# A change to a kernel

A Trainium2 kernel in raw Bass. Each change is traced through the code before it is run; then its result is given, and at the end why.

## The inputs

From the reference program:

~~~python
kernel_name = 'mk_macaron_d1_jaxref_r8_57b42b'
~~~

The reference program's inputs, by name, type and shape:

~~~text
L0_attn_x: float32 [32, 256, 128]
L0_attn_W_qk: float32 [128, 256]
L0_attn_b_qk: float32 [256]
L0_attn_W_v: float32 [128, 256]
L0_attn_b_v: float32 [256]
L0_attn_W_g: float32 [128, 256]
L0_attn_b_g: float32 [256]
L0_attn_W_o: float32 [256, 128]
L0_attn_b_o: float32 [128]
L0_ffn_Wfc_s: float32 [128, 512]
L0_ffn_bfc_s: float32 [512]
L0_ffn_Wproj_s: float32 [512, 128]
L0_ffn_bproj_s: float32 [128]
L0_ffn_Wr: float32 [128, 8]
L0_ffn_Wfc: float32 [8, 128, 512]
L0_ffn_bfc: float32 [8, 512]
L0_ffn_Wproj: float32 [8, 512, 128]
L0_ffn_bproj: float32 [8, 128]
~~~

## The kernel

This version passes the check below. Parts that the changes do not touch are left out, as marked.

~~~python
from contextlib import ExitStack
import numpy as np
import concourse.bass as bass
from concourse import mybir
F32 = mybir.dt.float32
F32R = mybir.dt.float32r
U32 = mybir.dt.uint32
I32 = mybir.dt.int32
ALU = mybir.AluOpType
ACT = mybir.ActivationFunctionType
AX = mybir.AxisListType
ds = bass.ds
P = 128
SEQ = 256
HEADS, KD, VD = 16, 8, 16
VB = HEADS * VD
HID = 512
NE = 8
EX = NE + 1
JOB = 512
SUB = JOB // P
CH = HID // P
TOKENS = 32 * SEQ
MOST = TOKENS // JOB
HALF_JOBS = MOST + NE - 1
JOBS = 2 * HALF_JOBS
LN_EPS = 1e-5
RMS_EPS = float(np.finfo(np.float32).eps)
DENOM_LO, DENOM_HI = 1.0, 50000.0
UP_RING, G_RING = 3, 16
PAIRS = HEADS // 2
QT = 4
S_RING, M_RING, A_RING, F_RING = 2, 3, 3, 2
ROUTE = 15
CAUSAL = 3 * P
C_ID, C_BEFORE, C_IOTA = 0, P, 2 * P
C_QLOW, C_KLOW = C_IOTA + NE, C_IOTA + NE + 1
C_LOWER = C_KLOW + 1
C_FULL = C_LOWER + NE * NE
C_JOB = C_FULL + MOST
C_SAME = C_JOB + HALF_JOBS
C_END = C_SAME + 2 * P
def ffn_phase(nc, m, name, load, store):
    tiles = m["tokens"] // JOB
    blocks = m["tokens"] // P
    all_jobs = tiles + JOBS
    middle = tiles + HALF_JOBS
    ctx = ExitStack()
    with ctx:
        def sb(n, shape, dt=F32):
            return ctx.enter_context(nc.sbuf_tensor(f"{name}_{n}", shape, dt))
        def pb(n, cols=512):
            return ctx.enter_context(nc.psum_tensor(f"{name}_{n}", [P, cols], F32))
        def sem(n):
            return ctx.enter_context(nc.semaphore(f"{name}_{n}"))
        x, w_hi, w_lo, const = m["x"], m["w_hi"], m["w_lo"], m["const"]
        ident, before = const[:, C_ID:C_ID + P], const[:, C_BEFORE:C_BEFORE + P]
        same_half = const[:, C_SAME:C_SAME + P]
        wr, biases = sb("wr", [P, NE]), sb("biases", [P, EX, CH + 1])
# ... lines 60 to 65 left out
        carrier = sb("carrier", [P, 1])
# ... lines 67 to 69 left out
        number, total = sb("number", [P, blocks]), sb("total", [P, 2 * NE])
        logits = sb("logits", [P, blocks, NE])
        chosen = sb("chosen", [P, NE, 2 * blocks])
        counts = sb("counts", [P, NE])
        ones = sb("ones", [P, P])
        passed = sb("passed", [P, 2 * NE, MOST])
        jobs_of, start, end, start_slot = (sb(n, [P, 2 * NE]) for n in ("jobs_of", "start", "end", "start_slot"))
        pairs = sb("pairs", [P, 2, NE, NE])
        ended, expert = sb("ended", [P, 2, HALF_JOBS, NE]), sb("expert", [P, JOBS])
        table = sb("table", [P, JOBS], I32)
        slot_f = sb("slot_f", [P, 2 * blocks])
        slot = sb("slot", [P, 2 * blocks], U32)
        xj = xf[1][:].rearrange("p (j c) -> p j c", j=SUB)
        x_hi, x_lo = sb("x_hi", [P, JOB], F32R), sb("x_lo", [P, JOB], F32R)
        h = [sb(f"h{i}", [P, 2 * JOB]) for i in range(4)]
        h_hi = [sb(f"h_hi{i}", [P, 2 * JOB], F32R) for i in range(2)]
        h_lo = [sb(f"h_lo{i}", [P, 2 * JOB], F32R) for i in range(2)]
        w_up = [sb(f"w_up{i}", [P, 2, HID], F32R) for i in range(2)]
        w_down = sb("w_down", [P, 2, HID], F32R)
        equal, key = (h[1][:, i * JOB:(i + 1) * JOB].rearrange("p (n e) -> p n e", e=NE) for i in range(2))
        counts_wide, slot_part = (h[i][:].rearrange("p (e c) -> p e c", e=NE) for i in range(2))
        bias_up, bias_down = [sb(f"bias_up{i}", [P, CH]) for i in range(2)], sb("bias_down", [P, 1])
        y_sb, y_rows = xf[0], sb("y_rows", [P, SUB, P])
        gathered_at = [h[i // 8][:, (i % 8) * P:(i % 8 + 1) * P] for i in range(G_RING)]
        stage = [h[i][:] for i in range(4)]
# ... lines 95 to 104 left out
        route, gap_done, egap_done, gate_step = sem("route"), sem("gap_done"), sem("egap_done"), sem("gate_step")
        counted, placed, totalled = sem("counted"), sem("placed"), sem("totalled")
        table_done, slots_done = sem("table_done"), sem("slots_done")
        x_loaded, x_turned, x_hi_done, x_lo_done = sem("x_loaded"), sem("x_turned"), sem("x_hi_done"), sem("x_lo_done")
        up_ready, down_ready = sem("up_ready"), sem("down_ready")
        up_done, gelu_done, hi_done, lo_done = sem("up_done"), sem("gelu_done"), sem("hi_done"), sem("lo_done")
        down_half, y_taken, y_turned = sem("down_half"), sem("y_taken"), sem("y_turned")
        rows_done, y_stored, x_updated = sem("rows_done"), sem("y_stored"), sem("x_updated")
# ... lines 113 to 117 left out
        STATS = 2 * SUB
        block = ctx.enter_context(nc.Block())
        def first(t):
            return isinstance(t, int) and t == 0
        def rows_of(dram, t, half):
            return dram[half][:, ds(SUB * t - SUB * (tiles + half * HALF_JOBS), SUB), :]
        @block.sync
        def _(sp):
            if load:
                sp.dma_start(x[:, 0:2 * SUB, :], m["x_dram"][:, 0:2 * SUB, :]).then_inc(loaded_x[0], 16)
                sp.dma_start(const[:], m["const_dram"]).then_inc(loaded_const, 16)
            for dst, src in ((wr[:], m["wr_dram"]), (biases[:], m["bias_dram"])):
                sp.dma_start(dst, src).then_inc(loaded_small, 16)
            if load:
                sp.dma_start(x[:, 2 * SUB:6 * SUB, :], m["x_dram"][:, 2 * SUB:6 * SUB, :]).then_inc(loaded_x[1], 16)
                for e in range(EX):
                    if e >= 4:
                        sp.wait_ge(w_lo_done, e - 3)
                    up, down = m["w_dram"][e]
                    sp.dma_start(stage[e % 4][:, 0:HID], up).then_inc(loaded_w[e], 16)
                    sp.dma_start(stage[e % 4][:, HID:].rearrange("p (c n) -> p c n", c=CH), down)\
                      .then_inc(loaded_w[e], 16)
                    if e == 1:
                        sp.dma_start(x[:, 6 * SUB:, :], m["x_dram"][:, 6 * SUB:, :]).then_inc(loaded_x[2], 16)
                sp.wait_ge(preset, 2)
                for t in range(JOBS):
                    at = SUB * (t % HALF_JOBS)
                    sp.dma_start(m["x_slots"][t // HALF_JOBS][:, at:at + SUB, :], y_rows[:]).then_inc(cleared, 16)
            def load_job(t, half=None):
                if not first(t):
                    sp.wait_ge(x_turned, t)
                src = rows_of(m["x_slots"], t, half) if half is not None else xn[:, ds(SUB * t, SUB), :]
                sp.dma_start(xj, src).then_inc(x_loaded, 16)
            sp.wait_ge(xn_done, blocks)
            sp.wait_ge(logits_done, tiles)
            load_job(0)
            with sp.Fori(1, tiles) as t:
                load_job(t)
            sp.wait_ge(scattered[0], 16 * (before_now + blocks))
            with sp.Fori(tiles, middle) as t:
                load_job(t, 0)
            sp.wait_ge(scattered[1], 16 * (before_now + blocks))
            with sp.Fori(middle, all_jobs) as t:
                load_job(t, 1)
            sp.wait_ge(y_stored, 16 * JOBS)
            if store:
                for t in range(tiles):
                    sp.wait_ge(combined, 2 * SUB * (t + 1))
                    sp.dma_start(m["out_dram"][:, SUB * t:SUB * (t + 1), :], x[:, SUB * t:SUB * (t + 1), :])\
                      .then_inc(stored, 16)
                sp.wait_ge(stored, 16 * tiles)
        @block.tensor
        def _(pe):
# ... lines 171 to 184 left out
            def place():
                pe.wait_ge(route, ROUTE)
                for e in range(NE):
                    last = pe.matmul(t_ps[:, e:e + 1], chosen[:, e, :], ones[:, 0:1], start=True, stop=True)
                last.then_inc(counted, 1)
                pe.wait_ge(route, ROUTE + 2)
                second = const[:, C_SAME + P:C_END]
                pe.matmul(b_ps[:, 0:NE], ones[:], counts[:], start=True, stop=True)
                pe.matmul(b_ps[:, NE:2 * NE], second, counts[:], start=True, stop=True).then_inc(totalled, 1)
                for e in range(NE):
                    out = r_ps[:, e * P:(e + 1) * P]
                    pe.matmul(out, before, chosen[:, e, :], start=True, stop=False)
                    last = pe.matmul(out, counts_wide[:, e, :], same_half, start=False, stop=True)
                last.then_inc(placed, 1)
# ... lines 199 to 203 left out
            def up(t, par, routed):
                pe.wait_ge(x_lo_done, t + 1)
                if routed:
                    pe.wait_ge(up_ready, t - tiles + 1)
                parts = (w_up[par][:, 0, :], w_up[par][:, 1, :]) if routed else (w_hi[:, 0, 0:HID], w_lo[:, 0, 0:HID])
                for c in range(CH):
                    q = CH * t + c
                    if c == 0 and not first(t) or c >= UP_RING:
                        pe.wait_ge(gelu_done, q if c == 0 else q - UP_RING + 1)
                    bank = up_ps[c % UP_RING]
                    hi, lo = (part[:, c * P:(c + 1) * P] for part in parts)
                    pe.matmul(bank[:], hi, x_hi[:], start=True, stop=False)
                    pe.matmul(bank[:], hi, x_lo[:], start=False, stop=False)
                    pe.matmul(bank[:], lo, x_hi[:], start=False, stop=True).then_inc(up_done, 1)
            def down(t, routed):
                if not first(t):
                    pe.wait_ge(y_taken, t)
                if routed:
                    pe.wait_ge(down_ready, t - tiles + 1)
                parts = (w_down[:, 0, :], w_down[:, 1, :]) if routed else (w_hi[:, 0, HID:], w_lo[:, 0, HID:])
                for c in range(CH):
                    if c % 2 == 0:
                        pe.wait_ge(lo_done, 2 * t + c // 2 + 1)
                    cols = slice((c % 2) * JOB, (c % 2 + 1) * JOB)
                    hi, lo = (part[:, c * P:(c + 1) * P] for part in parts)
                    a_hi, a_lo = h_hi[c // 2][:, cols], h_lo[c // 2][:, cols]
                    pe.matmul(y_ps[:], hi, a_hi, start=(c == 0), stop=False)
                    pe.matmul(y_ps[:], hi, a_lo, start=False, stop=False)
                    last = pe.matmul(y_ps[:], lo, a_hi, start=False, stop=(c == CH - 1))
                    if c % 2:
                        last.then_inc(down_half, 1)
            def back(t, routed):
                pe.wait_ge(y_taken, t + 1)
                if not routed:
                    if not first(t):
                        pe.wait_ge(x_updated, t)
                elif isinstance(t, int) and t == tiles:
                    pe.wait_ge(x_updated, tiles)
                else:
                    pe.wait_ge(rows_done, t - tiles)
                for j in range(SUB):
                    last = pe.transpose(b_ps[:, j * P:(j + 1) * P], y_sb[:, j * P:(j + 1) * P], ident)
                last.then_inc(y_turned, 1)
            def job(t, par, routed, before=None, two_before=None, more=True):
                up(t, par, routed)
                if more:
                    turn(t + 1)
                if two_before is not None:
                    back(t - 2, two_before)
                if before is not None:
                    down(t - 1, before)
            pe.wait_ge(preset, 1)
            pe.wait_ge(loaded_small, 32)
            if load:
# ... lines 258 to 279 left out
            job(all_jobs - 2, 0, True, True, True)
            job(all_jobs - 1, 1, True, True, True, more=False)
            back(all_jobs - 2, True)
            down(all_jobs - 1, True)
            back(all_jobs - 1, True)
        @block.scalar
        def _(act):
            def route_take(t):
                act.wait_ge(xn_turned, t + 1)
                if t >= 2:
                    act.wait_ge(logits_done, t - 1)
                act.activation(xf[t % 2][:], (t_ps, b_ps)[t % 2][:], ACT.Copy).then_inc(xf_done, 1)
            def split_weights(e):
                act.wait_ge(loaded_w[e], 32)
                act.activation(w_hi[:, e, :], stage[e % 4], ACT.Copy).then_inc(w_hi_done, 1)
            def take_x(t):
                act.wait_ge(x_turned, t + 1)
                if not first(t):
                    act.wait_ge(up_done, CH * t)
                act.activation(x_hi[:], t_ps[:], ACT.Copy).then_inc(x_hi_done, 1)
            def place_down(t):
                e = act.value_load(table[0:1, ds(t - tiles, 1)], min_val=1, max_val=NE)
                for i, part in enumerate((w_hi, w_lo)):
                    act.activation(w_down[:, i, :], part[:, ds(e, 1), HID:].squeeze(1), ACT.Copy)
                act.activation(bias_down[:], biases[:, ds(e, 1), CH:CH + 1].squeeze(1), ACT.Copy).then_inc(down_ready, 1)
            def hidden(t, par, routed, down_before):
                if routed:
                    act.wait_ge(up_ready, t - tiles + 1)
                bias = bias_up[par][:] if routed else biases[:, 0, 0:CH]
                for c in range(CH):
                    if c == 0 and down_before:
                        act.wait_ge(y_taken, t - 1)
                    if c % 2 == 0 and (not isinstance(t, int) or t >= 2):
                        act.wait_ge(lo_done, 2 * t - 3 + c // 2)
                    act.wait_ge(up_done, CH * t + c + 1)
                    act.activation(h[2 * par + c // 2][:, (c % 2) * JOB:(c % 2 + 1) * JOB], up_ps[c % UP_RING][:],
                                   ACT.Gelu_apprx_tanh, bias=bias[:, c:c + 1]).then_inc(gelu_done, 1)
                    if c == 1 and down_before:
                        place_down(t - 1)
            def take_y(t, routed):
                act.wait_ge(down_half, 2 * t + 2)
                if routed:
                    act.wait_ge(down_ready, t - tiles + 1)
                if not first(t):
                    act.wait_ge(y_turned, t)
                act.activation(y_sb[:], y_ps[:], ACT.Identity,
                               bias=bias_down[:] if routed else biases[:, 0, CH:CH + 1]).then_inc(y_taken, 1)
            def take_rows(t, half):
                act.wait_ge(y_turned, t + 1)
                if not isinstance(t, int) or t > tiles:
                    act.wait_ge(y_stored, 16 * (t - tiles))
                act.activation(y_rows[:].rearrange("p j c -> p (j c)"), b_ps[:], ACT.Copy).then_inc(rows_done, 1)
                act.wait_ge(rows_done, t - tiles + 1)
                act.dma_start(rows_of(m["y_slots"], t, half), y_rows[:]).then_inc(y_stored, 16)
            def job(t, par, routed, before=False, two_before=None, turn_next=True, half=0):
                if two_before is not None:
                    take_y(t - 2, two_before)
                hidden(t, par, routed, before)
                if turn_next:
                    take_x(t + 1)
                if two_before:
                    take_rows(t - 2, half)
# ... lines 342 to 347 left out
            job(0, 0, False)
            job(1, 1, False)
            with act.Fori(1, tiles // 2) as two:
                job(2 * two, 0, False, False, False)
                job(2 * two + 1, 1, False, False, False)
            act.wait_ge(table_done, 1)
            job(tiles, 0, True, False, False)
            job(tiles + 1, 1, True, True, False)
            if load:
                act.wait_ge(cleared, 16 * JOBS)
            job(tiles + 2, 0, True, True, True)
            job(tiles + 3, 1, True, True, True)
            with act.Fori(tiles // 2 + 2, middle // 2 + 1) as two:
                job(2 * two, 0, True, True, True)
                job(2 * two + 1, 1, True, True, True)
            job(middle + 1, 0, True, True, True)
            job(middle + 2, 1, True, True, True, half=1)
            with act.Fori(middle // 2 + 2, all_jobs // 2 - 1) as two:
                job(2 * two, 0, True, True, True, half=1)
                job(2 * two + 1, 1, True, True, True, half=1)
            job(all_jobs - 2, 0, True, True, True, half=1)
            job(all_jobs - 1, 1, True, True, True, turn_next=False, half=1)
            take_y(all_jobs - 2, True)
            act.wait_ge(y_taken, all_jobs - 1)
            place_down(all_jobs - 1)
            take_rows(all_jobs - 2, 1)
            take_y(all_jobs - 1, True)
            take_rows(all_jobs - 1, 1)
        @block.vector
        def _(dve):
            def route_stats(t):
                if load:
                    dve.wait_ge(loaded_x[0 if t < 2 else 1 if t < 6 else 2], 16)
                if t >= 2:
                    dve.wait_ge(rstd_done, t - 1)
# ... lines 383 to 396 left out
            def choose():
                wide = [P, blocks, NE]
                iota = const[:, C_IOTA:C_IOTA + NE].unsqueeze(1).to_broadcast(wide)
                dve.wait_ge(logits_done, tiles)
                dve.tensor_copy(logits[:].rearrange("p n e -> p (n e)"), r_ps[:, 0:blocks * NE]).then_inc(route, 1)
                for k in range(2):
                    base = 1 + 8 * k
                    one_hot = chosen[:].rearrange("p e (h k n) -> p k h n e", h=2, k=2)[:, k]
                    dve.wait_ge(route, base)
                    dve.tensor_reduce(best[k][:], logits[:], AX.X, ALU.max).then_inc(route, 1)
                    dve.wait_ge(route, base + 1)
                    dve.tensor_tensor(equal, logits[:], best[k][:].unsqueeze(2).to_broadcast(wide), ALU.is_equal)\
                       .then_inc(route, 1)
                    dve.wait_ge(route, base + 2)
                    dve.tensor_tensor(key, equal, iota, ALU.mult).then_inc(route, 1)
                    dve.wait_ge(route, base + 3)
                    dve.tensor_reduce(number[:], key, AX.X, ALU.min).then_inc(route, 1)
                    dve.wait_ge(route, base + 4)
                    for half in range(2):
                        rows = slice(half * blocks // 2, (half + 1) * blocks // 2)
                        dve.tensor_tensor(one_hot[:, half], number[:, rows].unsqueeze(2).to_broadcast([P, blocks // 2, NE]),
                                          iota[:, rows], ALU.is_equal).then_inc(route, 1)
                    if k == 0:
                        dve.wait_ge(route, base + 6)
                        for half in range(2):
                            rows = slice(half * blocks // 2, (half + 1) * blocks // 2)
                            dve.scalar_tensor_tensor(logits[:, rows], one_hot[:, half], -1e30, logits[:, rows],
                                                     ALU.mult, ALU.add).then_inc(route, 1)
                dve.tensor_tensor(gap[:], best[1][:], best[0][:], ALU.subtract).then_inc(gap_done, 1)
            def place():
                dve.wait_ge(counted, 1)
                dve.tensor_copy(counts[:], t_ps[:, 0:NE]).then_inc(route, 1)
                dve.tensor_copy(counts_wide, t_ps[:, 0:NE].unsqueeze(2).to_broadcast([P, NE, P])).then_inc(route, 1)
                dve.wait_ge(totalled, 1)
                halves = "p (h e) -> p h e"
                base = ROUTE + 2
                dve.tensor_copy(total[:], b_ps[:, 0:2 * NE]).then_inc(route, 1)
                dve.wait_ge(route, base + 1)
                dve.tensor_tensor(total[:, 0:NE], total[:, 0:NE], total[:, NE:], ALU.subtract).then_inc(route, 1)
                dve.wait_ge(route, base + 2)
                most = [P, 2 * NE, MOST]
                dve.tensor_tensor(passed[:], total[:].unsqueeze(2).to_broadcast(most),
                                  const[:, C_FULL:C_FULL + MOST].unsqueeze(1).to_broadcast(most), ALU.is_gt).then_inc(route, 1)
                dve.wait_ge(route, base + 3)
                dve.tensor_reduce(jobs_of[:], passed[:], AX.X, ALU.add).then_inc(route, 1)
                dve.wait_ge(route, base + 4)
                lower = const[:, C_LOWER:C_LOWER + NE * NE].rearrange("p (a b) -> p a b", a=NE)
                for half in range(2):
                    dve.tensor_tensor(pairs[:, half], jobs_of[:, half * NE:(half + 1) * NE].unsqueeze(1)
                                      .to_broadcast([P, NE, NE]), lower, ALU.mult).then_inc(route, 1)
                dve.wait_ge(route, base + 6)
                dve.tensor_reduce(start[:].rearrange(halves, h=2), pairs[:], AX.X, ALU.add).then_inc(route, 1)
                dve.wait_ge(route, base + 7)
                dve.tensor_tensor(end[:], start[:], jobs_of[:], ALU.add).then_inc(route, 1)
                dve.tensor_scalar(start_slot[:], start[:], float(JOB), None, ALU.mult).then_inc(route, 1)
                dve.wait_ge(route, base + 9)
                jobs = [P, HALF_JOBS, NE]
                for half in range(2):
                    dve.tensor_tensor(ended[:, half], end[:, half * NE:(half + 1) * NE].unsqueeze(1).to_broadcast(jobs),
                                      const[:, C_JOB:C_JOB + HALF_JOBS].unsqueeze(2).to_broadcast(jobs), ALU.is_le)\
                       .then_inc(route, 1)
                dve.wait_ge(route, base + 11)
                dve.tensor_reduce(expert[:].rearrange("p (h j) -> p h j", h=2), ended[:], AX.X, ALU.add).then_inc(route, 1)
                dve.wait_ge(route, base + 12)
                dve.tensor_scalar(expert[:], expert[:], float(NE - 1), 1.0, ALU.min, ALU.add).then_inc(route, 1)
                dve.wait_ge(route, base + 13)
                dve.tensor_copy(table[:], expert[:]).then_inc(table_done, 1)
                dve.wait_ge(placed, 1)
                wide = [P, NE, blocks]
                for half in range(2):
                    cols = slice(half * blocks, (half + 1) * blocks)
                    dve.tensor_tensor(slot_part[:, :, cols], r_ps[:].rearrange("p (e c) -> p e c", e=NE)[:, :, cols],
                                      start_slot[:, half * NE:(half + 1) * NE].unsqueeze(2).to_broadcast(wide), ALU.add)\
                       .then_inc(route, 1)
                dve.wait_ge(route, base + 15)
                dve.tensor_tensor(slot_part, slot_part, chosen[:], ALU.mult).then_inc(route, 1)
                dve.wait_ge(route, base + 16)
                dve.tensor_reduce(slot_f[:], slot_part.rearrange("p e c -> p c e"), AX.X, ALU.add).then_inc(route, 1)
                dve.wait_ge(route, base + 17)
                dve.tensor_copy(slot[:], slot_f[:]).then_inc(slots_done, 1)
            def split_x(t):
                dve.wait_ge(x_hi_done, t + 1)
                dve.tensor_tensor(x_lo[:], t_ps[:], x_hi[:].bitcast(F32), ALU.subtract).then_inc(x_lo_done, 1)
            def split_h(t, par, s):
                buf = h[2 * par + s]
                dve.wait_ge(gelu_done, CH * t + 2 * s + 2)
                if not first(t):
                    dve.wait_ge(down_half, 2 * t - 1 + s)
                dve.tensor_copy(h_hi[s][:], buf[:]).then_inc(hi_done, 1)
                dve.wait_ge(hi_done, 2 * t + s + 1)
                dve.tensor_tensor(h_lo[s][:], buf[:], h_hi[s][:].bitcast(F32), ALU.subtract).then_inc(lo_done, 1)
            def place_up(t, par):
                e = dve.value_load(table[0:1, ds(t - tiles, 1)], min_val=1, max_val=NE)
                dve.wait_ge(gelu_done, CH * (t - 1))
                dve.memset(carrier[:], 0.0)
                for i, part in enumerate((w_hi, w_lo)):
                    dve.tensor_copy(w_up[par][:, i, :], part[:, ds(e, 1), 0:HID].squeeze(1))
                dve.tensor_copy(bias_up[par][:], biases[:, ds(e, 1), 0:CH].squeeze(1)).then_inc(up_ready, 1)
            def update(t):
                dve.wait_ge(y_turned, t + 1)
                rows = x[:, ds(SUB * t, SUB), :].rearrange("p j c -> p (j c)")
                dve.scalar_tensor_tensor(rows, b_ps[:], 0.5, rows, ALU.mult, ALU.add).then_inc(x_updated, 1)
            def job(t, par, updates=True, turn_next=True, routed_next=True):
                if turn_next and routed_next:
                    place_up(t + 1, 1 - par)
                if turn_next:
                    split_x(t + 1)
                if updates:
                    update(t - 2)
                split_h(t, par, 0)
                split_h(t, par, 1)
            def combine(half, k):
# ... lines 509 to 514 left out
                dve.scalar_tensor_tensor(x[:, n, :], y, gate[:, choice, n:n + 1], x[:, n, :],
                                         ALU.mult, ALU.add).then_inc(combined, 1)
            dve.memset(half_neg[:], -0.5)
            dve.memset(eps[:], LN_EPS)
# ... lines 519 to 532 left out
            choose()
            place()
            split_x(0)
            job(0, 0, updates=False, routed_next=False)
            job(1, 1, updates=False, routed_next=False)
            with dve.Fori(1, tiles // 2 - 1) as two:
                job(2 * two, 0, routed_next=False)
                job(2 * two + 1, 1, routed_next=False)
            job(tiles - 2, 0, routed_next=False)
            dve.wait_ge(table_done, 1)
            for t in range(tiles - 1, tiles + 2):
                job(t, t % 2)
            with dve.Fori(tiles // 2 + 1, all_jobs // 2 - 1) as two:
# ... lines 546 to 549 left out
            dve.wait_ge(egap_done, 1)
            dve.tensor_scalar(egap1[:], egap[:], 2.0, 2.0, ALU.mult, ALU.add).then_inc(gate_step, 1)
            dve.wait_ge(gate_step, 1)
            dve.reciprocal(gate[:, 0, :], egap1[:]).then_inc(gate_step, 1)
# ... lines 554 to 562 left out
        def _(pool):
            pool.wait_ge(preset, 1)
            for t in range(tiles):
                pool.wait_ge(stats_step, STATS * (t + 1))
                if t:
                    pool.wait_ge(rstd_done, t)
                pool.tensor_tensor(veps[:], mv[t % 2][:, :, 1], eps[:], ALU.add).then_inc(var_eps, 1)
                pool.wait_ge(var_eps, t + 1)
                if t >= 2:
                    pool.wait_ge(xn_done, SUB * (t - 1))
                pool.tensor_tensor(rstd[t % 2][:], veps[:], half_neg[:], ALU.pow).then_inc(rstd_done, 1)
            pool.wait_ge(slots_done, 1)
            pool.wait_ge(xn_done, blocks)
            if load:
                pool.wait_ge(cleared, 16 * JOBS)
            def slots_of(half, k):
                col = half * blocks + (k % 2) * (blocks // 2) + k // 2
                return bass.IndirectOffsetOnAxis(ap=slot[:, col:col + 1], axis=0)
            for half in range(2):
                for k in range(blocks):
                    pool.indirect_dma_start(m["x_slot_rows"][half], slots_of(half, k), xn[:, half * blocks // 2 + k // 2, :], None)\
                        .then_inc(scattered[half], 16)
            pool.wait_ge(gap_done, 1)
            pool.tensor_tensor(egap[:], euler[:], gap[:], ALU.pow).then_inc(egap_done, 1)
            for half in range(2):
                pool.wait_ge(scattered[half], 16 * (before_now + blocks))
            pool.wait_ge(x_loaded, 16 * tiles)
            pool.wait_ge(y_stored, 16 * HALF_JOBS)
            for k in range(blocks):
                pool.indirect_dma_start(xn[:, k, :], None, m["y_slot_rows"][0], slots_of(0, k)).then_inc(gathered_half, 16)
            pool.wait_ge(lo_done, 2 * all_jobs)
            pool.wait_ge(y_stored, 16 * JOBS)
            for k in range(blocks):
                if k >= G_RING:
                    pool.wait_ge(combined, blocks + k - G_RING + 1)
                pool.indirect_dma_start(gathered_at[k % G_RING], None, m["y_slot_rows"][1], slots_of(1, k))\
                    .then_inc(gathered[k % G_RING], 16)
def retention_phase(nc, m):
    seqs = m["tokens"] // SEQ
    TB = SEQ // P
    ctx = ExitStack()
    with ctx:
        def sb(n, shape, dt=F32):
            return ctx.enter_context(nc.sbuf_tensor(f"ret_{n}", shape, dt))
        def pb(n, shape):
            return ctx.enter_context(nc.psum_tensor(f"ret_{n}", shape, F32))
        def sem(n):
            return ctx.enter_context(nc.semaphore(f"ret_{n}"))
# ... lines 611 to 637 left out
        carrier = sb("carrier", [P, 1])
# ... lines 639 to 664 left out
        STATS, NORM = 2 * TB, 5
        VG_ITEMS = TB
        ITEMS = QT + VG_ITEMS
        block = ctx.enter_context(nc.Block())
        def first(b):
            return isinstance(b, int) and b == 0
        def last_use(p, ring):
            return p - ring if p >= ring else max(q for q in range(PAIRS) if q % ring == p) - PAIRS
        @block.sync
        def _(sp):
            for dst, src in ((w_qk, m["w_qk_dram"]), (w_vg, m["w_vg_dram"]), (wo[:], m["w_o_dram"]), (bqk[:], m["b_qk_dram"]),
                             (bvg[:], m["b_vg_dram"].partition_broadcast(P)),
                             (bo[:], m["b_o_dram"].partition_broadcast(P))):
                sp.dma_start(dst, src).then_inc(loaded, 16)
            sp.wait_ge(split_lo, 2)
            sp.dma_start(mask[:], m["mask_dram"]).then_inc(loaded_mask, 16)
        @block.tensor
        def _(pe):
# ... lines 683 to 838 left out
        def _(act):
            def take_x(b):
                act.wait_ge(xn_turned, b + 1)
                if not first(b):
                    act.wait_ge(projected, ITEMS * b)
                act.activation(x_hi[:], t_ps[:, 0:SEQ], ACT.Copy).then_inc(x_hi_done, 1)
            def take_qk(b, par, g):
                act.wait_ge(projected, ITEMS * b + g + 1)
# ... lines 847 to 853 left out
                for k in range(2):
                    act.activation(f[g % F_RING][:, k, :], p_ps[:, k, :], ACT.Identity,
                                   bias=bqk[:, 2 * g + k:2 * g + k + 1]).then_inc(f_done, 1)
            def magnitudes(b, p):
                act.wait_ge(mask_done, PAIRS * b + p + 1)
# ... lines 859 to 861 left out
            def evict_r(b):
                act.wait_ge(mixed, PAIRS * (b + 1))
                if not first(b):
                    act.wait_ge(r_back, b)
                act.activation(r_turned[:], r_ps[:], ACT.Copy).then_inc(r_evicted, 1)
            def take_r(b):
                act.wait_ge(r_back, b + 1)
                if not first(b):
                    act.wait_ge(gated_turned, b)
                act.activation(r_sb[:], t_ps[:], ACT.Copy).then_inc(r_taken, 1)
                if not first(b):
                    act.wait_ge(out_done, b)
                act.activation(square[:], t_ps[:], ACT.Square).then_inc(square_done, 1)
            def take_sums(b):
                act.wait_ge(summed, PAIRS * (b + 1))
                if not first(b):
                    act.wait_ge(sums_turned, b)
                act.activation(sums[:], a_ps[:, 0:SEQ], ACT.Copy).then_inc(sums_taken, 1)
            def take_gated(b):
                act.wait_ge(gated_turned, b + 1)
                act.wait_ge(norm_step, NORM * (b + 1))
                act.activation(gated_t[:], t_ps[:], ACT.Copy).then_inc(gated_t_done, 1)
            def root(b):
                act.wait_ge(norm_step, NORM * b + 4)
# ... lines 886 to 943 left out
            def split_x(b):
                dve.wait_ge(x_hi_done, b + 1)
                dve.tensor_tensor(x_lo[:], t_ps[:, 0:SEQ], x_hi[:].bitcast(F32), ALU.subtract).then_inc(x_lo_done, 1)
# ... lines 947 to 999 left out
            def update(b):
                dve.wait_ge(out_done, b + 1)
                dve.wait_ge(bias_added, b + 1)
                rows = x[:, ds(TB * b, TB), :].rearrange("p j c -> p (j c)")
                dve.tensor_tensor(rows, t_ps[:, 0:SEQ], rows, ALU.add).then_inc(x_updated, 1)
# ... lines 1005 to 1069 left out
        def _(pool):
            def prep_rstd(b):
                pool.wait_ge(stats_step, STATS * (b + 1))
                if not first(b):
                    pool.wait_ge(xn_done, TB * b)
                pool.tensor_tensor(veps[:], mv[:, :, 1], eps[:], ALU.add).then_inc(var_eps, 1)
                pool.wait_ge(var_eps, b + 1)
                pool.tensor_tensor(rstd[:], veps[:], half_neg[:], ALU.pow).then_inc(rstd_done, 1)
            def add_bias(b):
                pool.wait_ge(xn_done, TB * (b + 1))
                rows = x[:, ds(TB * b, TB), :]
                pool.tensor_tensor(rows, rows, bo[:].unsqueeze(1).to_broadcast([P, TB, P]), ALU.add).then_inc(bias_added, 1)
            def apply_gates(b, par):
                pool.wait_ge(r_taken, b + 1)
                flat = r_sb[:].rearrange("p (j c) -> p j c", j=TB)
                pool.tensor_tensor(flat, flat, gates[par][:], ALU.mult).then_inc(r_gated, 1)
            def sequence(b, par, prep=True):
                if prep:
                    add_bias(b + 1)
                if not first(b):
                    apply_gates(b - 1, 1 - par)
                if prep and not (isinstance(b, int) and b == seqs - 2):
                    prep_rstd(b + 2)
            pool.wait_ge(preset, 3)
            prep_rstd(0)
            pool.wait_ge(loaded, 96)
            add_bias(0)
            prep_rstd(1)
            sequence(0, 0)
            sequence(1, 1)
            with pool.Fori(1, seqs // 2 - 1) as two:
                sequence(2 * two, 0)
                sequence(2 * two + 1, 1)
            sequence(seqs - 2, 0)
            sequence(seqs - 1, 1, prep=False)
            apply_gates(seqs - 1, 1)
def build(nc, x, const, mask, w_qk, b_qk, w_vg, b_vg, w_o, b_o, wfc_s, wproj_s, wr, wfc, wproj, biases,
# ... lines 1107 to 1109 left out
    with ctx:
        def sb(n, shape, dt=F32):
            return ctx.enter_context(nc.sbuf_tensor(n, shape, dt))
        m = {
            "tokens": tokens,
            "scattered": [ctx.enter_context(nc.semaphore(f"scattered{i}")) for i in range(2)],
            "gathered_half": ctx.enter_context(nc.semaphore("gathered_half")),
            "gathered": [ctx.enter_context(nc.semaphore(f"gathered{i}")) for i in range(G_RING)],
            "x": sb("x", [P, tokens // P, P]),
            "w_hi": sb("w_hi", [P, EX, 2 * HID], F32R),
            "w_lo": sb("w_lo", [P, EX, 2 * HID], F32R),
# ... lines 1121 to 1140 left out
    blocks = (full[P:, :, P:], full[:P, :, :P], full[:P, :, P:])
    return np.ascontiguousarray(np.concatenate(blocks, axis=2)).astype(np.float32)
# ... lines 1143 to 1150 left out
    half = np.arange(P) // (P // 2)
# ... lines 1152 to 1157 left out
def kernel(L0_attn_x, L0_attn_W_qk, L0_attn_b_qk, L0_attn_W_v, L0_attn_b_v, L0_attn_W_g, L0_attn_b_g,
# ... lines 1159 to 1186 left out
    for name, a in arrays.items():
        a = np.ascontiguousarray(a)
        feeds[f"in_{name}"] = a
        args.append(nc.dram_tensor(f"in_{name}", a.shape, mybir.dt.from_np(a.dtype), kind="ExternalInput").ap())
    for name in ("x_slots", "y_slots"):
        args.append([nc.dram_tensor(f"{name}{half}", (HALF_JOBS * JOB, P), F32).ap() for half in range(2)])
    args.append(nc.dram_tensor("out", feeds["in_x"].shape, F32, kind="ExternalOutput").ap())
# ... lines 1194 to 1197 left out
~~~

## The check

Each version is built for the chip and then run in the instruction-level simulator with its race detector on. The run must end, and the outputs must be finite and agree with the reference within bounds. A version can fail by a data race, a semaphore race, a deadlock, NaN or inf, wrong values, a read of memory that it has not written, or a refusal by the build. The simulator fills memory that was never written with NaN and refuses most reads of bytes that still belong to an earlier tile. The race detector takes semaphore waits and drains, with what follows from them, as order. Queue order serves between TensorE's matmuls and transposes, except in the row-tile case below; on another engine it does not order a compute instruction's write after an earlier compute instruction's read, whatever the distance. It also counts as data races, when nothing orders them, two engines on one PSUM bank and 32-partition quadrant, reads included; two matmuls from different row tiles of one tiling mode into one bank and quadrant; and two Pool instructions in which different Q7 cores both read or both write the same 16 partitions, the cores being counted from each operand's start partition. A wait on an engine's compute instruction covers its earlier compute instructions. Most reads of SBUF or PSUM bytes last written under another tensor's name are refused, padding included.

## Change 1, to the kernel above

~~~diff
--- before.py
+++ after.py
@@ -72,12 +72,10 @@
         chosen = sb("chosen", [P, NE, 2 * blocks])
         counts = sb("counts", [P, NE])
         ones = sb("ones", [P, P])
-        passed = sb("passed", [P, 2 * NE, MOST])
         jobs_of, start, end, start_slot = (sb(n, [P, 2 * NE]) for n in ("jobs_of", "start", "end", "start_slot"))
         pairs = sb("pairs", [P, 2, NE, NE])
-        ended, expert = sb("ended", [P, 2, HALF_JOBS, NE]), sb("expert", [P, JOBS])
+        expert = sb("expert", [P, JOBS])
         table = sb("table", [P, JOBS], I32)
-        slot_f = sb("slot_f", [P, 2 * blocks])
         slot = sb("slot", [P, 2 * blocks], U32)
         xj = xf[1][:].rearrange("p (j c) -> p j c", j=SUB)
         x_hi, x_lo = sb("x_hi", [P, JOB], F32R), sb("x_lo", [P, JOB], F32R)
@@ -85,10 +83,13 @@
         h_hi = [sb(f"h_hi{i}", [P, 2 * JOB], F32R) for i in range(2)]
         h_lo = [sb(f"h_lo{i}", [P, 2 * JOB], F32R) for i in range(2)]
         w_up = [sb(f"w_up{i}", [P, 2, HID], F32R) for i in range(2)]
-        w_down = sb("w_down", [P, 2, HID], F32R)
+        w_down = [sb(f"w_down{i}", [P, 2, HID], F32R) for i in range(2)]
         equal, key = (h[1][:, i * JOB:(i + 1) * JOB].rearrange("p (n e) -> p n e", e=NE) for i in range(2))
         counts_wide, slot_part = (h[i][:].rearrange("p (e c) -> p e c", e=NE) for i in range(2))
-        bias_up, bias_down = [sb(f"bias_up{i}", [P, CH]) for i in range(2)], sb("bias_down", [P, 1])
+        passed = h[2][:, 0:2 * NE * MOST].rearrange("p (n m) -> p n m", m=MOST)
+        ended = h[3][:, 0:2 * HALF_JOBS * NE].rearrange("p (h j e) -> p h j e", h=2, e=NE)
+        slot_f = h[3][:, JOB:JOB + 2 * blocks]
+        bias_up, bias_down = ([sb(f"bias_{n}{i}", [P, k]) for i in range(2)] for n, k in (("up", CH), ("down", 1)))
         y_sb, y_rows = xf[0], sb("y_rows", [P, SUB, P])
         gathered_at = [h[i // 8][:, (i % 8) * P:(i % 8 + 1) * P] for i in range(G_RING)]
         stage = [h[i][:] for i in range(4)]
@@ -106,7 +107,7 @@
         counted, placed, totalled = sem("counted"), sem("placed"), sem("totalled")
         table_done, slots_done = sem("table_done"), sem("slots_done")
         x_loaded, x_turned, x_hi_done, x_lo_done = sem("x_loaded"), sem("x_turned"), sem("x_hi_done"), sem("x_lo_done")
-        up_ready, down_ready = sem("up_ready"), sem("down_ready")
+        up_ready, down_ready = ([sem(f"{n}_ready{i}") for i in range(2)] for n in ("up", "down"))
         up_done, gelu_done, hi_done, lo_done = sem("up_done"), sem("gelu_done"), sem("hi_done"), sem("lo_done")
         down_half, y_taken, y_turned = sem("down_half"), sem("y_taken"), sem("y_turned")
         rows_done, y_stored, x_updated = sem("rows_done"), sem("y_stored"), sem("x_updated")
@@ -119,6 +120,8 @@
         block = ctx.enter_context(nc.Block())
         def first(t):
             return isinstance(t, int) and t == 0
+        def ready_at(t, par):
+            return 24 * (t - tiles - par) + 48
         def rows_of(dram, t, half):
             return dram[half][:, ds(SUB * t - SUB * (tiles + half * HALF_JOBS), SUB), :]
         @block.sync
@@ -148,17 +151,40 @@
                     sp.wait_ge(x_turned, t)
                 src = rows_of(m["x_slots"], t, half) if half is not None else xn[:, ds(SUB * t, SUB), :]
                 sp.dma_start(xj, src).then_inc(x_loaded, 16)
+            def place_up(t, par):
+                e = sp.value_load(table[0:1, ds(t - tiles, 1)], min_val=1, max_val=NE)
+                sp.wait_ge(gelu_done, CH * (t - 1))
+                for i, part in enumerate((w_hi, w_lo)):
+                    sp.dma_start(w_up[par][:, i, :].bitcast(F32), part[:, ds(e, 1), 0:HID].squeeze(1).bitcast(F32)).then_inc(up_ready[par], 16)
+                sp.dma_start(bias_up[par][:], biases[:, ds(e, 1), 0:CH].squeeze(1)).then_inc(up_ready[par], 16)
+            def place_down(t, par):
+                e = sp.value_load(table[0:1, ds(t - tiles, 1)], min_val=1, max_val=NE)
+                sp.wait_ge(y_taken, t - 1)
+                for i, part in enumerate((w_hi, w_lo)):
+                    sp.dma_start(w_down[par][:, i, :].bitcast(F32), part[:, ds(e, 1), HID:].squeeze(1).bitcast(F32)).then_inc(down_ready[par], 16)
+                sp.dma_start(bias_down[par][:], biases[:, ds(e, 1), CH:CH + 1].squeeze(1)).then_inc(down_ready[par], 16)
+            def load_routed(t, par, half, placed_before=True):
+                load_job(t, half)
+                place_up(t, par)
+                if placed_before:
+                    place_down(t - 1, 1 - par)
             sp.wait_ge(xn_done, blocks)
             sp.wait_ge(logits_done, tiles)
             load_job(0)
             with sp.Fori(1, tiles) as t:
                 load_job(t)
             sp.wait_ge(scattered[0], 16 * (before_now + blocks))
-            with sp.Fori(tiles, middle) as t:
-                load_job(t, 0)
+            sp.wait_ge(table_done, 1)
+            load_routed(tiles, 0, 0, placed_before=False)
+            with sp.Fori(tiles // 2, middle // 2) as two:
+                load_routed(2 * two + 1, 1, 0)
+                load_routed(2 * two + 2, 0, 0)
             sp.wait_ge(scattered[1], 16 * (before_now + blocks))
-            with sp.Fori(middle, all_jobs) as t:
-                load_job(t, 1)
+            with sp.Fori(middle // 2, all_jobs // 2 - 1) as two:
+                load_routed(2 * two + 1, 1, 1)
+                load_routed(2 * two + 2, 0, 1)
+            load_routed(all_jobs - 1, 1, 1)
+            place_down(all_jobs - 1, 1)
             sp.wait_ge(y_stored, 16 * JOBS)
             if store:
                 for t in range(tiles):
@@ -204,7 +230,7 @@
             def up(t, par, routed):
                 pe.wait_ge(x_lo_done, t + 1)
                 if routed:
-                    pe.wait_ge(up_ready, t - tiles + 1)
+                    pe.wait_ge(up_ready[par], ready_at(t, par))
                 parts = (w_up[par][:, 0, :], w_up[par][:, 1, :]) if routed else (w_hi[:, 0, 0:HID], w_lo[:, 0, 0:HID])
                 for c in range(CH):
                     q = CH * t + c
@@ -215,12 +241,12 @@
                     pe.matmul(bank[:], hi, x_hi[:], start=True, stop=False)
                     pe.matmul(bank[:], hi, x_lo[:], start=False, stop=False)
                     pe.matmul(bank[:], lo, x_hi[:], start=False, stop=True).then_inc(up_done, 1)
-            def down(t, routed):
+            def down(t, par, routed):
                 if not first(t):
                     pe.wait_ge(y_taken, t)
                 if routed:
-                    pe.wait_ge(down_ready, t - tiles + 1)
-                parts = (w_down[:, 0, :], w_down[:, 1, :]) if routed else (w_hi[:, 0, HID:], w_lo[:, 0, HID:])
+                    pe.wait_ge(down_ready[par], ready_at(t, par))
+                parts = (w_down[par][:, 0, :], w_down[par][:, 1, :]) if routed else (w_hi[:, 0, HID:], w_lo[:, 0, HID:])
                 for c in range(CH):
                     if c % 2 == 0:
                         pe.wait_ge(lo_done, 2 * t + c // 2 + 1)
@@ -251,7 +277,7 @@
                 if two_before is not None:
                     back(t - 2, two_before)
                 if before is not None:
-                    down(t - 1, before)
+                    down(t - 1, 1 - par, before)
             pe.wait_ge(preset, 1)
             pe.wait_ge(loaded_small, 32)
             if load:
@@ -280,7 +306,7 @@
             job(all_jobs - 2, 0, True, True, True)
             job(all_jobs - 1, 1, True, True, True, more=False)
             back(all_jobs - 2, True)
-            down(all_jobs - 1, True)
+            down(all_jobs - 1, 1, True)
             back(all_jobs - 1, True)
         @block.scalar
         def _(act):
@@ -297,33 +323,24 @@
                 if not first(t):
                     act.wait_ge(up_done, CH * t)
                 act.activation(x_hi[:], t_ps[:], ACT.Copy).then_inc(x_hi_done, 1)
-            def place_down(t):
-                e = act.value_load(table[0:1, ds(t - tiles, 1)], min_val=1, max_val=NE)
-                for i, part in enumerate((w_hi, w_lo)):
-                    act.activation(w_down[:, i, :], part[:, ds(e, 1), HID:].squeeze(1), ACT.Copy)
-                act.activation(bias_down[:], biases[:, ds(e, 1), CH:CH + 1].squeeze(1), ACT.Copy).then_inc(down_ready, 1)
-            def hidden(t, par, routed, down_before):
+            def hidden(t, par, routed):
                 if routed:
-                    act.wait_ge(up_ready, t - tiles + 1)
+                    act.wait_ge(up_ready[par], ready_at(t, par))
                 bias = bias_up[par][:] if routed else biases[:, 0, 0:CH]
                 for c in range(CH):
-                    if c == 0 and down_before:
-                        act.wait_ge(y_taken, t - 1)
                     if c % 2 == 0 and (not isinstance(t, int) or t >= 2):
                         act.wait_ge(lo_done, 2 * t - 3 + c // 2)
                     act.wait_ge(up_done, CH * t + c + 1)
                     act.activation(h[2 * par + c // 2][:, (c % 2) * JOB:(c % 2 + 1) * JOB], up_ps[c % UP_RING][:],
                                    ACT.Gelu_apprx_tanh, bias=bias[:, c:c + 1]).then_inc(gelu_done, 1)
-                    if c == 1 and down_before:
-                        place_down(t - 1)
-            def take_y(t, routed):
+            def take_y(t, par, routed):
                 act.wait_ge(down_half, 2 * t + 2)
                 if routed:
-                    act.wait_ge(down_ready, t - tiles + 1)
+                    act.wait_ge(down_ready[par], ready_at(t, par))
                 if not first(t):
                     act.wait_ge(y_turned, t)
                 act.activation(y_sb[:], y_ps[:], ACT.Identity,
-                               bias=bias_down[:] if routed else biases[:, 0, CH:CH + 1]).then_inc(y_taken, 1)
+                               bias=bias_down[par][:] if routed else biases[:, 0, CH:CH + 1]).then_inc(y_taken, 1)
             def take_rows(t, half):
                 act.wait_ge(y_turned, t + 1)
                 if not isinstance(t, int) or t > tiles:
@@ -331,10 +348,10 @@
                 act.activation(y_rows[:].rearrange("p j c -> p (j c)"), b_ps[:], ACT.Copy).then_inc(rows_done, 1)
                 act.wait_ge(rows_done, t - tiles + 1)
                 act.dma_start(rows_of(m["y_slots"], t, half), y_rows[:]).then_inc(y_stored, 16)
-            def job(t, par, routed, before=False, two_before=None, turn_next=True, half=0):
+            def job(t, par, routed, two_before=None, turn_next=True, half=0):
                 if two_before is not None:
-                    take_y(t - 2, two_before)
-                hidden(t, par, routed, before)
+                    take_y(t - 2, par, two_before)
+                hidden(t, par, routed)
                 if turn_next:
                     take_x(t + 1)
                 if two_before:
@@ -348,30 +365,28 @@
             job(0, 0, False)
             job(1, 1, False)
             with act.Fori(1, tiles // 2) as two:
-                job(2 * two, 0, False, False, False)
-                job(2 * two + 1, 1, False, False, False)
+                job(2 * two, 0, False, False)
+                job(2 * two + 1, 1, False, False)
             act.wait_ge(table_done, 1)
-            job(tiles, 0, True, False, False)
-            job(tiles + 1, 1, True, True, False)
+            job(tiles, 0, True, False)
+            job(tiles + 1, 1, True, False)
             if load:
                 act.wait_ge(cleared, 16 * JOBS)
-            job(tiles + 2, 0, True, True, True)
-            job(tiles + 3, 1, True, True, True)
+            job(tiles + 2, 0, True, True)
+            job(tiles + 3, 1, True, True)
             with act.Fori(tiles // 2 + 2, middle // 2 + 1) as two:
-                job(2 * two, 0, True, True, True)
-                job(2 * two + 1, 1, True, True, True)
-            job(middle + 1, 0, True, True, True)
-            job(middle + 2, 1, True, True, True, half=1)
+                job(2 * two, 0, True, True)
+                job(2 * two + 1, 1, True, True)
+            job(middle + 1, 0, True, True)
+            job(middle + 2, 1, True, True, half=1)
             with act.Fori(middle // 2 + 2, all_jobs // 2 - 1) as two:
-                job(2 * two, 0, True, True, True, half=1)
-                job(2 * two + 1, 1, True, True, True, half=1)
-            job(all_jobs - 2, 0, True, True, True, half=1)
-            job(all_jobs - 1, 1, True, True, True, turn_next=False, half=1)
-            take_y(all_jobs - 2, True)
-            act.wait_ge(y_taken, all_jobs - 1)
-            place_down(all_jobs - 1)
+                job(2 * two, 0, True, True, half=1)
+                job(2 * two + 1, 1, True, True, half=1)
+            job(all_jobs - 2, 0, True, True, half=1)
+            job(all_jobs - 1, 1, True, True, turn_next=False, half=1)
+            take_y(all_jobs - 2, 0, True)
             take_rows(all_jobs - 2, 1)
-            take_y(all_jobs - 1, True)
+            take_y(all_jobs - 1, 1, True)
             take_rows(all_jobs - 1, 1)
         @block.vector
         def _(dve):
@@ -435,10 +450,10 @@
                 dve.tensor_tensor(total[:, 0:NE], total[:, 0:NE], total[:, NE:], ALU.subtract).then_inc(route, 1)
                 dve.wait_ge(route, base + 2)
                 most = [P, 2 * NE, MOST]
-                dve.tensor_tensor(passed[:], total[:].unsqueeze(2).to_broadcast(most),
+                dve.tensor_tensor(passed, total[:].unsqueeze(2).to_broadcast(most),
                                   const[:, C_FULL:C_FULL + MOST].unsqueeze(1).to_broadcast(most), ALU.is_gt).then_inc(route, 1)
                 dve.wait_ge(route, base + 3)
-                dve.tensor_reduce(jobs_of[:], passed[:], AX.X, ALU.add).then_inc(route, 1)
+                dve.tensor_reduce(jobs_of[:], passed, AX.X, ALU.add).then_inc(route, 1)
                 dve.wait_ge(route, base + 4)
                 lower = const[:, C_LOWER:C_LOWER + NE * NE].rearrange("p (a b) -> p a b", a=NE)
                 for half in range(2):
@@ -456,7 +471,7 @@
                                       const[:, C_JOB:C_JOB + HALF_JOBS].unsqueeze(2).to_broadcast(jobs), ALU.is_le)\
                        .then_inc(route, 1)
                 dve.wait_ge(route, base + 11)
-                dve.tensor_reduce(expert[:].rearrange("p (h j) -> p h j", h=2), ended[:], AX.X, ALU.add).then_inc(route, 1)
+                dve.tensor_reduce(expert[:].rearrange("p (h j) -> p h j", h=2), ended, AX.X, ALU.add).then_inc(route, 1)
                 dve.wait_ge(route, base + 12)
                 dve.tensor_scalar(expert[:], expert[:], float(NE - 1), 1.0, ALU.min, ALU.add).then_inc(route, 1)
                 dve.wait_ge(route, base + 13)
@@ -471,9 +486,9 @@
                 dve.wait_ge(route, base + 15)
                 dve.tensor_tensor(slot_part, slot_part, chosen[:], ALU.mult).then_inc(route, 1)
                 dve.wait_ge(route, base + 16)
-                dve.tensor_reduce(slot_f[:], slot_part.rearrange("p e c -> p c e"), AX.X, ALU.add).then_inc(route, 1)
+                dve.tensor_reduce(slot_f, slot_part.rearrange("p e c -> p c e"), AX.X, ALU.add).then_inc(route, 1)
                 dve.wait_ge(route, base + 17)
-                dve.tensor_copy(slot[:], slot_f[:]).then_inc(slots_done, 1)
+                dve.tensor_copy(slot[:], slot_f).then_inc(slots_done, 1)
             def split_x(t):
                 dve.wait_ge(x_hi_done, t + 1)
                 dve.tensor_tensor(x_lo[:], t_ps[:], x_hi[:].bitcast(F32), ALU.subtract).then_inc(x_lo_done, 1)
@@ -485,20 +500,11 @@
                 dve.tensor_copy(h_hi[s][:], buf[:]).then_inc(hi_done, 1)
                 dve.wait_ge(hi_done, 2 * t + s + 1)
                 dve.tensor_tensor(h_lo[s][:], buf[:], h_hi[s][:].bitcast(F32), ALU.subtract).then_inc(lo_done, 1)
-            def place_up(t, par):
-                e = dve.value_load(table[0:1, ds(t - tiles, 1)], min_val=1, max_val=NE)
-                dve.wait_ge(gelu_done, CH * (t - 1))
-                dve.memset(carrier[:], 0.0)
-                for i, part in enumerate((w_hi, w_lo)):
-                    dve.tensor_copy(w_up[par][:, i, :], part[:, ds(e, 1), 0:HID].squeeze(1))
-                dve.tensor_copy(bias_up[par][:], biases[:, ds(e, 1), 0:CH].squeeze(1)).then_inc(up_ready, 1)
             def update(t):
                 dve.wait_ge(y_turned, t + 1)
                 rows = x[:, ds(SUB * t, SUB), :].rearrange("p j c -> p (j c)")
                 dve.scalar_tensor_tensor(rows, b_ps[:], 0.5, rows, ALU.mult, ALU.add).then_inc(x_updated, 1)
-            def job(t, par, updates=True, turn_next=True, routed_next=True):
-                if turn_next and routed_next:
-                    place_up(t + 1, 1 - par)
+            def job(t, par, updates=True, turn_next=True):
                 if turn_next:
                     split_x(t + 1)
                 if updates:
@@ -533,13 +539,12 @@
             choose()
             place()
             split_x(0)
-            job(0, 0, updates=False, routed_next=False)
-            job(1, 1, updates=False, routed_next=False)
+            job(0, 0, updates=False)
+            job(1, 1, updates=False)
             with dve.Fori(1, tiles // 2 - 1) as two:
-                job(2 * two, 0, routed_next=False)
-                job(2 * two + 1, 1, routed_next=False)
-            job(tiles - 2, 0, routed_next=False)
-            dve.wait_ge(table_done, 1)
+                job(2 * two, 0)
+                job(2 * two + 1, 1)
+            job(tiles - 2, 0)
             for t in range(tiles - 1, tiles + 2):
                 job(t, t % 2)
             with dve.Fori(tiles // 2 + 1, all_jobs // 2 - 1) as two:
~~~

### Trace

**Step 1. The hunks.**
- Allocations: `passed`, `ended` and `slot_f` stop being tensors. They become views of `h[2]`, `h[3]` and `h[3]`.
- `w_down` and `bias_down` become rings of two. `up_ready` and `down_ready` become two semaphores each. `ready_at` gives the new thresholds.
- SP: new `place_up`, `place_down` and `load_routed`. Expert weights and biases now go SBUF to SBUF by DMA, and the routed loops are rewritten in pairs.
- PE: `up` and `down` wait on the parity semaphores, and `down` takes `par`.
- ACT: `place_down` and its waits go, and `take_y` takes `par`.
- DVE: `place_up`, its wait on `gelu_done` and the wait on `table_done` go. `place` uses the views.

**Step 2. Trips of the SP loops.** Taking 8192 tokens, `tiles` = 16, `HALF_JOBS` = 23, `middle` = 39 and `all_jobs` = 62.
- Job 16 is loaded alone with parity 0.
- `Fori(8, 19)` gives 17,18 up to 37,38.
- `Fori(19, 30)` gives 39,40 up to 59,60, and then 61 comes alone.
- Half 0 is 16..38 and half 1 is 39..61, so the split falls exactly at `middle`, although 39 is odd.
- Every odd job has parity 1. `place_down` runs for 16..60 inside `load_routed`, and for 61 at the end. None is missing or repeated.

**Step 3. Thresholds.** `24 * (t - tiles - par) + 48` gives 48 for job 16 (par 0), 48 for 17 (par 1), 96 for 18 and 48 + 24·44 = 1104 for 61. Each placement posts three DMAs of 16. Parity 1 has 23 jobs, and 23·48 = 1104, so the counts agree.

Can increments of a later job fill an earlier wait? The Trainium skill's DMA page warns that two DMAs in flight on one semaphore can do this. Here each wait asks for the full sum of its three DMAs. The next three on that semaphore are issued only after `sp.wait_ge(gelu_done, CH * (t - 1))`, that is after job t-2's gelus, which followed both of its `up_ready` waits (PE and ACT). For `down_ready`, `sp.wait_ge(y_taken, t - 1)` means `take_y(t-2)` finished, after its own wait and after `down(t-2)`. No foreign increment can reach a pending wait.

**Step 4. Overwrites of the rings.**
- `w_up[par]` at job 18: the last reader is `up(16)`. The wait is `gelu_done` ≥ 68, which is all gelus of jobs 0..16. Each followed `up_done`, so the matmuls are complete. `bias_up` is read by those same gelus.
- `y_taken` ≥ 17 is `take_y(16)`, which waited `down_half` ≥ 34.
- The first routed users are covered because unrouted jobs read `w_hi` and `w_lo`.
- In `take_y(t - 2, par, ...)` the parity of t-2 equals that of t. `down(t - 1, 1 - par, ...)` is also right.

These orders close.

**Step 5. Sources of the new DMAs.** `w_hi`, `w_lo` and `biases` must be complete before SP reads them. `gelu_done` covers earlier ACT work. `table_done` is a late DVE instruction and covers earlier DVE work. The bodies that split `w_lo` are left out, but the stage reuse wait `w_lo_done, e - 3` counts them. `table` is read by SP after `sp.wait_ge(table_done, 1)`, and nothing rewrites it in the phase.

**Step 6. DMA legality.** Would SP perform a cast? The DMA page says that a float32r source is read as float32, so a float32r destination casts, and that only GpSimd may do this. Both sides here are `.bitcast(F32)`, so it is a plain copy. Shapes are [128,512] on both sides, and [128,4] and [128,1] for biases. Partitions are in dim 0 and the last dim is contiguous. A register offset on an SBUF source already occurs in `load_job`. The bits in `w_hi` were written as F32R, so the matmul values are unchanged. Whether the builder objects to a float32r operand whose last writer was an F32 copy is not settled by the Trainium skill. It stays a residual risk.

**Step 7. Deadlock on the in-order SP.**
- `load_job(t)` needs `turn(t-1)`, which is in PE job t-2.
- `place_up(t)` needs the gelus of t-2.
- `place_down(t-1)` needs `take_y(t-3)`, which opens ACT job t-1 and needs `down(t-3)` from PE job t-2. That uses the placement made in `load_routed(t-2)`.
- Nothing SP waits for needs `load_routed(t)` itself.
- Middle trip, t = 39: `scattered[1]` depends on Pool, `slots_done` and `cleared`, not on job 38.
- Last: `place_down(61)` needs `y_taken` ≥ 60, which is `take_y(59)`, at the start of ACT job 61. Its `up_ready` was issued before.

No cycle.

**Step 8. The views in `h`.** `passed` takes columns 0..255 of `h[2]`. `ended` takes 2·23·8 = 368 columns of `h[3]`. `slot_f` takes 512..639. They are disjoint, and also disjoint from `equal`, `key`, `counts_wide` and `slot_part` in `h[0]` and `h[1]`.

Earlier use: the stages of experts 6 and 7. The call order is partly left out, but expert 8's stage is `h[0]`, which `counts_wide` already overwrites before `passed`. The DVE waits on `route` before writing `passed` and `ended` cover its earlier reads.

Later use: ACT writes `h[2]` in job 1, after `up_done`, hence after `x_lo_done`, a DVE instruction behind `place()`. The bytes are read under the names that wrote them.

**Step 9. Removed DVE and ACT waits.** Did `gelu_done` in `place_up` protect `x_lo`? `split_x(t+1)` still waits `x_hi_done`, which follows `up_done, CH * (t+1)` in `take_x`. `split_h` keeps its `gelu_done` and `down_half` waits. The removed ACT wait on `y_taken` guarded only the old `bias_down` and `w_down`. The hidden DVE calls at the tail are unchanged context, and the signature they need loses only `routed_next`.

**Step 10. Space.** Added: 4096 bytes of `w_down` and a 4-byte bias. Removed: 1024 + 1472 + 512 = 3008. Net about 1.1 KB. Printed tensors (w_hi/w_lo 73728, x 32768, h 16384, h_hi/h_lo 16384, w_up 8192, w_down 8192, the rest), plus `xn` at an inferred 32768 and `xf` at 4096, come to about 210 KB of about 212,800 bytes. Several small tensors are left out, so the total cannot be finished. It is tight but shows no overflow.

**Step 11. Weighing.** No fault was followed to the end. The riskiest access is the DMA into `w_down[par]`, closed by `sp.wait_ge(y_taken, t - 1)`. Left over are the builder's view of float32r writers and the tight space. The forecast is a pass.

Verdict before the run: it passes the check (chance of passing: 68 in 100).

### Result

The version passed the check. It also gave the right result on a Trainium2 chip.

## Why change 1 passed

A near version failed with a semaphore race:

~~~text
SemaphoreRace: PE (I-1007) waits for semaphore $158 ffn1_up_ready >= 48, which can be met by SP (I-168) (incremented it to 16), SP (I-171) (incremented it to 32), SP (I-178) (incremented it to 48) and also by SP (I-171) (incremented it to 32), SP (I-178) (incremented it to 48), SP (I-222) (incremented it to 64): on hardware the wait may pass after either.
~~~

From that version to this one:

~~~diff
--- before.py
+++ after.py
@@ -108,5 +108,5 @@
         table_done, slots_done = sem("table_done"), sem("slots_done")
         x_loaded, x_turned, x_hi_done, x_lo_done = sem("x_loaded"), sem("x_turned"), sem("x_hi_done"), sem("x_lo_done")
-        up_ready, down_ready = sem("up_ready"), sem("down_ready")
+        up_ready, down_ready = ([sem(f"{n}_ready{i}") for i in range(2)] for n in ("up", "down"))
         up_done, gelu_done, hi_done, lo_done = sem("up_done"), sem("gelu_done"), sem("hi_done"), sem("lo_done")
         down_half, y_taken, y_turned = sem("down_half"), sem("y_taken"), sem("y_turned")
@@ -121,4 +121,6 @@
         def first(t):
             return isinstance(t, int) and t == 0
+        def ready_at(t, par):
+            return 24 * (t - tiles - par) + 48
         def rows_of(dram, t, half):
             return dram[half][:, ds(SUB * t - SUB * (tiles + half * HALF_JOBS), SUB), :]
@@ -154,12 +156,12 @@
                 sp.wait_ge(gelu_done, CH * (t - 1))
                 for i, part in enumerate((w_hi, w_lo)):
-                    sp.dma_start(w_up[par][:, i, :].bitcast(F32), part[:, ds(e, 1), 0:HID].squeeze(1).bitcast(F32)).then_inc(up_ready, 16)
-                sp.dma_start(bias_up[par][:], biases[:, ds(e, 1), 0:CH].squeeze(1)).then_inc(up_ready, 16)
+                    sp.dma_start(w_up[par][:, i, :].bitcast(F32), part[:, ds(e, 1), 0:HID].squeeze(1).bitcast(F32)).then_inc(up_ready[par], 16)
+                sp.dma_start(bias_up[par][:], biases[:, ds(e, 1), 0:CH].squeeze(1)).then_inc(up_ready[par], 16)
             def place_down(t, par):
                 e = sp.value_load(table[0:1, ds(t - tiles, 1)], min_val=1, max_val=NE)
                 sp.wait_ge(y_taken, t - 1)
                 for i, part in enumerate((w_hi, w_lo)):
-                    sp.dma_start(w_down[par][:, i, :].bitcast(F32), part[:, ds(e, 1), HID:].squeeze(1).bitcast(F32)).then_inc(down_ready, 16)
-                sp.dma_start(bias_down[par][:], biases[:, ds(e, 1), CH:CH + 1].squeeze(1)).then_inc(down_ready, 16)
+                    sp.dma_start(w_down[par][:, i, :].bitcast(F32), part[:, ds(e, 1), HID:].squeeze(1).bitcast(F32)).then_inc(down_ready[par], 16)
+                sp.dma_start(bias_down[par][:], biases[:, ds(e, 1), CH:CH + 1].squeeze(1)).then_inc(down_ready[par], 16)
             def load_routed(t, par, half, placed_before=True):
                 load_job(t, half)
@@ -229,5 +231,5 @@
                 pe.wait_ge(x_lo_done, t + 1)
                 if routed:
-                    pe.wait_ge(up_ready, 48 * (t - tiles + 1))
+                    pe.wait_ge(up_ready[par], ready_at(t, par))
                 parts = (w_up[par][:, 0, :], w_up[par][:, 1, :]) if routed else (w_hi[:, 0, 0:HID], w_lo[:, 0, 0:HID])
                 for c in range(CH):
@@ -244,5 +246,5 @@
                     pe.wait_ge(y_taken, t)
                 if routed:
-                    pe.wait_ge(down_ready, 48 * (t - tiles + 1))
+                    pe.wait_ge(down_ready[par], ready_at(t, par))
                 parts = (w_down[par][:, 0, :], w_down[par][:, 1, :]) if routed else (w_hi[:, 0, HID:], w_lo[:, 0, HID:])
                 for c in range(CH):
@@ -324,5 +326,5 @@
             def hidden(t, par, routed):
                 if routed:
-                    act.wait_ge(up_ready, 48 * (t - tiles + 1))
+                    act.wait_ge(up_ready[par], ready_at(t, par))
                 bias = bias_up[par][:] if routed else biases[:, 0, 0:CH]
                 for c in range(CH):
@@ -335,5 +337,5 @@
                 act.wait_ge(down_half, 2 * t + 2)
                 if routed:
-                    act.wait_ge(down_ready, 48 * (t - tiles + 1))
+                    act.wait_ge(down_ready[par], ready_at(t, par))
                 if not first(t):
                     act.wait_ge(y_turned, t)
~~~

The easiest place to break was the counting of placement DMAs. `load_routed(t)` issues three DMAs into `w_up[par]` and the bias. The next `load_routed` issues three more for the other parity after `load_job`'s wait on `x_turned`, which `turn(t - 1)` in PE job t-2 meets, and `sp.wait_ge(gelu_done, CH * (t - 1))`. For job 17 the `gelu_done` wait is 64, which the gelus of jobs 0 to 15 reach; job 16's `up` need not have passed its wait, and nothing makes SP wait for job 16's three DMAs. Two jobs' placements can therefore be in flight together.

With one `up_ready`, the near version's message shows it: PE waits for `>= 48`, which SP's I-168, I-171 and I-178 can meet, or I-171, I-178 and I-222 without I-168. I-222 is likely the first DMA of job 17's placement. On the chip `up(16)` could then read weights that have not landed.

The split `up_ready[par]`, with `ready_at(t, par)`, keeps job 17's increments off job 16's semaphore. The next increments on parity 0 belong to job 18, behind `gelu_done` 68, which needs job 16's gelus and so both its waits. `down_ready[par]` holds in the same way through `sp.wait_ge(y_taken, t - 1)`. The rule comes from the message; the Trainium skill's DMA page agrees, asking for one semaphore per in-flight slot.

The trace in hindsight. The forecast was right. Step 3 decided it: it asked whether a later job's increments could fill an earlier wait, and closed that with the parity split and `gelu_done`. Its 48, 96 and 1104 recount correctly, as do 68, 17 and 34 in step 4 and the loop trips in step 2.

Step 10 recounts as well: the second `w_down` is [P, 2, HID] float32r, 4096 bytes per partition, "Removed: 1024 + 1472 + 512 = 3008" holds, and the net is 1092 bytes.

Steps 5, 8 and 10 rested partly on left-out lines. The result settles the doubts over float32r writers (step 6) and space (step 10): the build accepted both, and the chip's output was right.

To carry over. When weight copies move from compute engines to several DMAs per job counted on one semaphore, check whether the next job's DMAs are ordered after the earlier job's wait, or after the increments that this wait counts; if after neither, add such an order or give each in-flight slot its own semaphore.
